# A change to a kernel

A Trainium2 kernel in raw Bass. Each change is traced through the code before it is run; then its result is given, and at the end why.

## The inputs

From the reference program:

~~~python
kernel_name = 'mk_gnn_preln_d4_gnn_r32_57c94d'
~~~

The reference program's inputs, by name, type and shape:

~~~text
x: float32 [3125, 64]
src: int32 [50000]
dst: int32 [50000]
edge_attr_16: float32 [50000, 16]
edge_attr_3: float32 [50000, 3]
edge_weight: float32 [50000]
L0_gnn_We: float32 [16, 64]
L0_gnn_be: float32 [64]
L0_gnn_W1: float32 [64, 64]
L0_gnn_b1: float32 [64]
L0_gnn_W2: float32 [64, 64]
L0_gnn_b2: float32 [64]
L2_gnn_W_node: float32 [3, 64, 64]
L2_gnn_W_e1: float32 [3, 3, 64]
L2_gnn_b_e1: float32 [3, 64]
L2_gnn_W_e2: float32 [3, 64, 64]
L2_gnn_b_e2: float32 [3, 64]
L2_gnn_Wa1: float32 [3, 131, 64]
L2_gnn_ba1: float32 [3, 64]
L2_gnn_Wa2: float32 [3, 64, 1]
L2_gnn_ba2: float32 [3, 1]
L2_gnn_bias: float32 [3, 64]
L2_gnn_ln_g: float32 [3, 64]
L2_gnn_ln_b: float32 [3, 64]
L3_gnn_W: float32 [64, 128]
L3_gnn_bn_gamma: float32 [64]
L3_gnn_bn_beta: float32 [64]
L3_gnn_bn_mean: float32 [64]
L3_gnn_bn_var: float32 [64]
~~~

## The kernel

This version passes the check below. Parts that the changes do not touch are left out, as marked.

~~~python
from contextlib import ExitStack
import concourse.bass as bass
from concourse import mybir
F32 = mybir.dt.float32
BF16 = mybir.dt.bfloat16
F16 = mybir.dt.float16
I16 = mybir.dt.int16
I32 = mybir.dt.int32
ALU = mybir.AluOpType
ACT = mybir.ActivationFunctionType
AX_X = mybir.AxisListType.X
N, E, D = 3125, 50000, 64
LO, HI = 125, 25
EP, EJ = 125, 400
DA, DB = 16, 3
T = 416
K = 4
U = 8
CH = 4
UC = U // CH
CT = K * UC
BODY = K * U
NB = T // BODY
assert NB * BODY == T and T >= E // 128 + HI
R = 4
STEPS, ALPHA = 10, 0.1
LAYERS = 3
LN_EPS = 1e-5
C = 24
C_ATT3, C_ONE, C_W, C_KEY, C_OTHER = DA, DA + DB, DA + DB + 1, DA + DB + 2, DA + DB + 3
C2, C2_KEY, C2_OTHER = 4, 0, 1
SG = 8
G2 = EJ // SG // 2
ROUND = 12582912.0
CB = 4
CG = -(-HI // CB)
CW = CB * LO
BINS = HI * CG
PER2 = 11
PER_U = (5, 6)
PER_BODY = PER2 * U // 2
STEPS_D = NB * PER_BODY
TABLE_W = 576
assert STEPS_D >= T - 1 + BINS - HI and STEPS_D <= TABLE_W and HI - (CG - 1) * CB == 1
EV = 2
EO = 4
DB0 = 6
NR = 8
GROUPS = (3, 3, 3, 3, 2, 3)
NG = len(GROUPS)
GROUP_AT = [NR + sum(GROUPS[:g]) for g in range(NG)]
assert NR + sum(GROUPS) == HI and GROUPS[-1] * CW <= HI * D
LATE_G = min(g for g in range(NG) if GROUP_AT[g] + GROUPS[g] > (CG - 2) * CB)
TURN_BANK = (6, 7, 5)
assert NR <= (CG - 2) * CB
GR, GC, GP = 4, EJ // 4, 32
CHUNKS = [4] + [8] * 12
CHUNK_AT = [sum(CHUNKS[:c]) for c in range(len(CHUNKS))]
NC_ = len(CHUNKS)
CR = max(CHUNKS)
assert sum(CHUNKS) == GC and GR * CHUNKS[0] == 2 * SG and CR * GR == 2 * 2 * SG
JR = 8
EP_L0, EP_L2, EP_L3 = 0, 1, 1 + LAYERS
AB, AP, MW = 7, 68, 96
assert (AB - 1) * AP + MW <= 512 and 4 * AB >= HI and AP > D
ACC_LAST = (HI - 1) // AB * 512 + (HI - 1) % AB * AP
QB = 4
NQ = -(-HI // QB)
def gnn_kernel(nc, x, src, dst, edge_attr_16, edge_attr_3, edge_weight,
# ... lines 70 to 72 left out
    with ExitStack() as ctx:
        def sb(name, shape, dt=F32):
            return ctx.enter_context(nc.sbuf_tensor(name, shape, dt))
        def sem(name):
            return ctx.enter_context(nc.semaphore(name))
        rows_dst = nc.dram_tensor("rows_dst", [128 * T, C], F32).ap()
        rows_src = nc.dram_tensor("rows_src", [128 * T, C2], F32).ap()
        dense = nc.dram_tensor("dense", [CG, 128, HI, CW], F32).ap()
        table = nc.dram_tensor("table", [N, D], F32).ap()
        table2 = nc.dram_tensor("table2", [N, 2 * D], F32).ap()
        pair_rows = nc.dram_tensor("pair_rows", [GR, GC, EP], F16).ap()
        dst_rows = nc.dram_tensor("dst_rows", [GR, GC, EP], F16).ap()
        steps_of = nc.dram_tensor("steps_of", [3, BINS + 1], F32).ap()
        starts = nc.dram_tensor("starts", [2, HI], F32).ap()
# ... lines 87 to 150 left out
        WORDS = 35700
# ... lines 152 to 168 left out
        TABLES = 4 * TABLE_W + BINS + 1
        KEEP_FROM = WORDS - TABLES - HI * (CG * CB)
        used[0] = KEEP_FROM
        assert KEEP_FROM % 4 == 0 and TABLE_W % 4 == 0 and PER_BODY % 4 == 0
        bank_of = carve([1, TABLE_W], I32)
        need = carve([1, TABLE_W], I32)
# ... lines 175 to 280 left out
        ps = ctx.enter_context(nc.psum_tensor("ps", [128, 8, 512], F32))
        flat = ps[:].rearrange("p b c -> p (b c)")
        def count_of(q):
            return min(QB, HI - q * QB)
        def projected_bank(q, side, width):
            return ps[0:LO, q % 3 * 2 + side, 0:QB // 2 * width].rearrange("p (j c) -> p j c", c=width)
        def projected(q, first, last, width):
            n = count_of(q)
            if n == 1:
                return ps[0:LO, q % 3 * 2, first:last].unsqueeze(1)
            return ps[0:LO, q % 3 * 2:q % 3 * 2 + 2, 0:QB // 2 * width].rearrange("p i (j c) -> p j i c", c=width)[:, :, :, first:last]
        def group_of(a, q, first=0, last=D):
            a = a[:, q * QB:q * QB + count_of(q), first:last]
            return a if count_of(q) == 1 else a.rearrange("p (j i) c -> p j i c", i=2)
        def over_group(a, q):
            return a.unsqueeze(1).to_broadcast([LO, 1, D]) if count_of(q) == 1 else a.unsqueeze(1).unsqueeze(1).to_broadcast([LO, QB // 2, 2, D])
        def turned_pairs(q):
            return ps[:, 6 + q % 2, 0:QB // 2 * 128].rearrange("p (j c) -> p j c", c=128)
        def groups_before(ph):
            return ph * NQ
        def hidden_half(side, n):
            return ps[side * D:(side + 1) * D, side, 0:n * 128].rearrange("p (j c) -> p j c", c=128)[:, :, 0:LO]
        def mlp_bank(q, side):
            return ps[0:LO, 2 + q % 2 * 2 + side, 0:QB // 2 * D].rearrange("p (j d) -> p j d", d=D)
        def mlp_out(q):
            if count_of(q) == 1:
                return ps[0:LO, 2 + q % 2 * 2, 0:D].unsqueeze(1)
            return ps[0:LO, 2 + q % 2 * 2:4 + q % 2 * 2, 0:QB // 2 * D].rearrange("p i (j d) -> p j i d", d=D)
        FB = HI // AB
        acc_full = ps[0:LO, 0:FB, 0:AB * AP].rearrange("p g (b c) -> p g b c", b=AB)
        acc_rest = ps[0:LO, FB, 0:(HI - FB * AB) * AP].rearrange("p (b c) -> p b c", c=AP)
        def in_full(a):
            return a[:, 0:FB * AB].rearrange("p (g b) d -> p g b d", g=FB)
        def in_rest(a):
            return a[:, FB * AB:HI]
        def lin(u):
            return ps[:, 4 + u % 2, 0:K * D].rearrange("p (k d) -> p k d", k=K)
        LT = 3 * D
        local_ps = ps[:, 4:6, 0:2 * LT].rearrange("p q (k s d) -> p q k s d", k=2, s=3)
        edge_ps = ps[:, 4:6, 2 * LT:2 * LT + 2 * D].rearrange("p q (k d) -> p q k d", k=2)
        def payT0(v_):
            return ps[0:K * C, 4 + v_ % 2, K * D:K * D + 128]
        def payT_ps(bank):
            return ps[0:K * C, bank, 0:128]
# ... lines 325 to 352 left out
        pay_in = [sem(f"pay_in{c}") for c in range(CH)]
        gathered = [sem(f"gathered{u}") for u in range(U)]
        slots_free = sem("slots_free")
        acc_done = sem("acc_done")
# ... lines 357 to 431 left out
        def layer_loads(l):
            a = [(wn[0:D, :], W_node[l]), (wn[D:128, :], W_node[l]), (wa1[:, 0, :], Wa1[l, D:2 * D]), (wa1[:, 1, :], Wa1[l, 0:D]),
                 (we2[0:D, 0:D], W_e2[l]), (we2[D:2 * D, D:2 * D], W_e2[l]),
                 (wa2r[:], Wa2[l].rearrange("c o -> (c o)").partition_broadcast(128)),
                 (ba2c[:], ba2[l].partition_broadcast(128)),
                 (be2r[:], b_e2[l].partition_broadcast(LO))]
            for k in range(K):
                q, f = k // 2, (k % 2) * D
                r, o = C * k + C_ATT3, C * k + C_ONE
                a += [(wz[r:r + DB, k, :], Wa1[l, 2 * D:2 * D + DB]), (wz[o:o + 1, k, :], ba1[l].unsqueeze(0)),
                      (wt[r:r + DB, q, f:f + D], W_e1[l]), (wt[o:o + 1, q, f:f + D], b_e1[l].unsqueeze(0))]
            return a
        LW = 9 + 4 * K
        def norm_loads(l):
            return [(biasr[:], bias2[l].partition_broadcast(LO)), (lngr[:], ln_g[l].partition_broadcast(LO)),
                    (lnbr[:], ln_b[l].partition_broadcast(LO))]
        def hold(eng, semaphore, value):
            eng.wait_ge(semaphore, value)
            eng.sem_inc(held, 1)
        def load_values(eng, at_, lowest, highest):
            _, values = nc.values_load_multi_w_load_instructions(
                at_, engines=(eng.engine,), min_val=lowest, max_val=highest, skip_runtime_bounds_check_because=
                "the tables are worked out from counts of edges, and every entry is within its bounds by construction")
            return values
        def load_counts(eng, at_, lowest, highest):
            _, values = nc.values_load_multi_w_load_instructions(at_, engines=(eng.engine,), min_val=lowest, max_val=highest)
            return values
        def first_step(u):
            return u // 2 * PER2 + u % 2 * PER_U[0]
        def fours(eng, tables):
            held_values = {}
            def fetch(i, u):
                lo_, hi_ = first_step(u) // 4, (first_step(u) + PER_U[u % 2] - 1) // 4
                for q in range(lo_, hi_ + 1):
                    if u == 0 or q > (first_step(u) - 1) // 4:
                        for name, (table_, lowest, highest) in tables.items():
                            values = load_values(eng, table_[0:1, bass.ds(i * PER_BODY + 4 * q, 4)], lowest, highest)
                            for k in range(4):
                                held_values[name, 4 * q + k] = values[k]
            return held_values, fetch
        def over_units(ops, turn):
            for u in range(U):
                turn(0, u, min(u, 2), True)
            with ops.Fori(1, NB - 1) as i:
                for u in range(U):
                    turn(i, u, 2, True)
            for u in range(U):
                turn(NB - 1, u, 2, u + 1 < U)
        def of(array, v):
            return array[:, v % R]
        block = ctx.enter_context(nc.Block())
        @block.sync
        def _(sp):
            sp.dma_start(key_i[:, 1, :], dst.rearrange("(p j) -> p j", p=EP)).then_inc(loaded0, 16)
            sp.dma_start(key_i[:, 0, :], src.rearrange("(p j) -> p j", p=EP)).then_inc(loaded0, 16)
            for to, frm in loads:
                sp.dma_start(to, frm).then_inc(loaded, 16)
            sp.dma_start(wgt, edge_weight.rearrange("(p j) -> p j", p=EP)).then_inc(at_loaded, 16)
            sp.wait_ge(keys_copied, 2)
            for s, to in enumerate((pair_rows, dst_rows)):
                sp.dma_start(to.rearrange("g r e -> r g e"),
                             turned_keys[:, s, :].rearrange("r (g e) -> r g e", g=GR)).then_inc(keys_out, 16)
            sp.wait_ge(keys_out, 16 * 2)
            def load_pairs(c):
                r0, n = CHUNK_AT[c], CHUNKS[c]
                sp.dma_start(pair_in[:, c % 2, :, 0:n * EP],
                             pair_rows[:, r0:r0 + n, :].rearrange("g r e -> g (r e)").partition_broadcast(EP)).then_inc(pair_loaded[c % 2], 16)
            def load_dsts(m):
                r0, n = CHUNK_AT[m % NC_], CHUNKS[m % NC_]
                for g in range(GR):
                    sp.dma_start(dst_in[GP * g:GP * (g + 1), m % 2, 0:n * EP],
                                 dst_rows[g, r0:r0 + n, :].rearrange("r e -> (r e)").partition_broadcast(GP)).then_inc(dst_loaded[m % 2], 16)
            for c in range(2):
                load_pairs(c)
                load_dsts(c)
            sp.wait_ge(consts, 2)
            by_part = rows_dst.rearrange("(p t) c -> p t c", p=128)
            for i in range(8):
                n = T // 8
                sp.dma_start(by_part[:, i * n:(i + 1) * n, :], fill).then_inc(filled, 16)
            sp.dma_start(at16, edge_attr_16.rearrange("(p j) c -> p j c", p=EP)).then_inc(at16_loaded, 16)
            sp.dma_start(at3, edge_attr_3.rearrange("(p j) c -> p j c", p=EP)).then_inc(at_loaded, 16)
            for c in range(2, NC_):
                sp.wait_ge(compared, GR * sum(CHUNKS[0:c - 1]))
                load_pairs(c)
                sp.wait_ge(oneT_ready, c - 1)
                load_dsts(c)
            for to, frm in block_loads:
                sp.dma_start(to, frm).then_inc(loaded, 16)
            for i in range(4):
                n = T // 4
                sp.dma_start(rows_src.rearrange("(p t) c -> p t c", p=128)[:, i * n:(i + 1) * n, :], fill2).then_inc(src_filled, 16)
            for m in range(NC_, 2 * NC_):
                sp.wait_ge(oneT_ready, m - 1)
                load_dsts(m)
            sp.wait_ge(starts_made, 1)
            for x in range(3):
                sp.dma_start(steps_of[x, 1:BINS + 1].rearrange("(d g) -> d g", d=HI), step_of_bin[:, x, :]).then_inc(starts_out, 16)
            for x in range(3):
                sp.dma_start(steps_of[x:x + 1, 0:1], zero).then_inc(starts_out, 16)
            sp.dma_start(starts[0].unsqueeze(1), d_start[0:HI, :]).then_inc(starts_out, 16)
            sp.dma_start(starts[1].unsqueeze(0), start_of[0:1, :]).then_inc(starts_out, 16)
            sp.wait_ge(starts_out, 16 * 8)
            for h, (b0, n) in enumerate(((0, LO), (LO, BINS - LO))):
                for x, first in enumerate((1, 1, 1, 0, 0)):
                    sp.dma_start(bin_col[0:n, 2 * x + h:2 * x + h + 1],
                                 steps_of[(0, 1, 2, 1, 2)[x], first + b0:first + b0 + n].unsqueeze(1)).then_inc(starts_in, 16)
            for x in range(2):
                sp.dma_start(start_col[0:HI, x:x + 1], starts[x].unsqueeze(1)).then_inc(starts_in, 16)
            sp.dma_start(bin_end_f[:, 0:BINS - 1], steps_of[0:1, 2:BINS + 1]).then_inc(starts_in, 16)
            def write_projected(to, frm, ph):
                for q in range(NQ):
                    sp.wait_ge(proj_read, groups_before(ph) + (q + 2))
                    bl = slice(q * QB, q * QB + count_of(q))
                    for p in (slice(0, 112), slice(112, LO)):
                        sp.dma_start(to[p, bl], frm[p, bl]).then_inc(table_in, 16)
            def write_table(to, frm, n):
                sp.wait_ge(node_ready, n + 1)
                for p in (slice(0, 112), slice(112, LO)):
                    sp.dma_start(to[p], frm[p]).then_inc(table_in, 16)
            def stream(ep, frm, to):
                view = frm.rearrange("(p t) c -> p t c", p=128)
                with sp.Fori(0, NB) as i:
                    m = ep * NB + i
                    for c in range(CH):
                        sp.wait_ge(slots_free, m * U + (c + 1) * UC)
                        sp.dma_start(to[:, c, :, :], view[:, bass.ds(i * BODY + c * CT, CT), :]).then_inc(pay_in[c], 16)
            table_sb = table.rearrange("(p h) d -> p h d", p=LO)
            table2_sb = table2.rearrange("(p h) d -> p h d", p=LO)
            write_table(table_sb, hs[:], EP_L0)
            for h in range(2):
                sp.wait_ge(scattered[h], 16 * SG * G2)
            sp.wait_ge(blk_ready, 1)
            quarter = T // 4
            for i in range(4):
                ts = slice(i * quarter, (i + 1) * quarter)
                sp.dma_start(all_rows[:, ts, :], by_part[:, ts, :]).then_inc(all_in, 16)
            stream(EP_L0, rows_dst, pay)
            sp.wait_ge(acc_done, 1)
            for g in range(EO):
                sp.wait_ge(ev_out[g], 16 * (1 + len(range(g, BINS, EO))))
            for c in range(CG - 1):
                sp.dma_start(kept[:, c], dense[c, :, 0:NR, :]).then_inc(kept_in, 16)
            sp.dma_start(kept_last, dense[CG - 1, :, :, 0:LO]).then_inc(kept_in, 16)
            sp.wait_ge(layer1_start, 1)
            with sp.Fori(0, STEPS) as s:
                with sp.Fori(0, CG - 1) as c:
                    for g in range(NG):
                        sp.wait_ge(slot_used, (s * (CG - 1) + c) * NG + (g + 1))
                        if g == NG - 1:
                            sp.wait_ge(last_slot_free, 1)
                        sp.dma_start(slots[g], dense[bass.ds(c, 1), :, GROUP_AT[g]:GROUP_AT[g] + GROUPS[g], :].rearrange(
                            "o p b w -> (o p) b w")).then_inc(slot_in[g], 16)
            for l in range(LAYERS):
                sp.wait_ge(acc_done, l + EP_L2)
                for to, frm in layer_loads(l):
                    sp.dma_start(to, frm).then_inc(layer_w, 16)
                sp.wait_ge(layer_w_free, l + 1)
                for to, frm in norm_loads(l):
                    sp.dma_start(to, frm).then_inc(norm_w, 16)
                write_projected(table2_sb, tab2, l + 1)
                stream(l + EP_L2, rows_dst, pay)
            write_projected(table_sb, t1[:], LAYERS + 1)
            for h in range(2):
                sp.wait_ge(scattered[h], 2 * 16 * SG * G2)
            stream(EP_L3, rows_src, pay2)
            sp.wait_ge(node_ready, EP_L3 + 2)
            sp.dma_start(out.rearrange("(p h) d -> p h d", p=LO), xs[:]).then_inc(out_done, 16)
            sp.wait_ge(out_done, 16)
        @block.gpsimd
        def _(pool):
            nc.gpsimd.iota(iota_row[:], [[1, 128]], base=0, channel_multiplier=0, allow_small_or_imprecise_dtypes=True)
            nc.gpsimd.iota(iota_p[:], [[0, 1]], base=0, channel_multiplier=1, allow_small_or_imprecise_dtypes=True)
            nc.gpsimd.iota(iota_t, [[1, TABLE_W]], base=0, channel_multiplier=0, allow_small_or_imprecise_dtypes=True)
            nc.gpsimd.iota(iota_d, [[0, GR], [1, GP]], base=0, channel_multiplier=0, allow_small_or_imprecise_dtypes=True)
            nc.gpsimd.iota(iota_g, [[1, GR], [0, GP]], base=0, channel_multiplier=0, allow_small_or_imprecise_dtypes=True)
            nc.gpsimd.memset(earlier[:, :, 0:1], 0.0)
            nc.gpsimd.memset(one_each[:], 1.0)
            nc.gpsimd.memset(all_d[:], 1.0)
            nc.gpsimd.memset(zero[:], 0.0)
            nc.gpsimd.memset(bin_col[:], 0.0)
            pool.drain()
            pool.sem_inc(consts, 1)
            nc.gpsimd.memset(stage[:, :, :, 0:C_ONE], 0.0)
            nc.gpsimd.memset(stage[:, :, :, C_ONE:C_ONE + 1], 1.0)
            nc.gpsimd.memset(stage[:, :, :, C_ONE + 1:C], 0.0)
            nc.gpsimd.memset(wl0[:], 0.0)
            nc.gpsimd.memset(wz[:], 0.0)
            nc.gpsimd.memset(wt[:], 0.0)
            nc.gpsimd.memset(we2[:], 0.0)
            nc.gpsimd.memset(floors[:, 0:LAYERS - 1], 0.0)
            nc.gpsimd.memset(floors[:, LAYERS - 1:LAYERS], -3.0e38)
            nc.gpsimd.memset(fill[:, :, 0:C_KEY], 0.0)
            nc.gpsimd.memset(fill[:, :, C_KEY:C_KEY + 1], -1.0)
            nc.gpsimd.memset(fill[:, :, C_KEY + 1:C], 0.0)
            nc.gpsimd.memset(fill2[:, :, C2_KEY:C2_KEY + 1], -1.0)
            nc.gpsimd.memset(fill2[:, :, C2_KEY + 1:C2], 0.0)
            pool.drain()
            pool.sem_inc(consts, 1)
            def scatter(n, to, copies, places, width, other=None):
                def prepare(i, h, wait):
                    js = bass.ds((i * 2 + h) * SG, SG)
                    if wait:
                        hold(pool, scattered[h], (i + n * G2) * (16 * SG))
                    for lo_c, hi_c, part in copies:
                        if hi_c is None and lo_c == other:
                            nc.gpsimd.tensor_copy(stage[:, h, :, lo_c].bitcast(I32), part[:, js])
                        elif hi_c is None:
                            nc.gpsimd.tensor_copy(stage[:, h, :, lo_c], part[:, js])
                        else:
                            nc.gpsimd.tensor_copy(stage[:, h, :, lo_c:hi_c], part[:, js, 0:hi_c - lo_c])
                    nc.gpsimd.tensor_copy(stage_at[:, h, :], places[:, js]).then_inc(staged, 1)
                def send(h, columns):
                    for j in columns:
                        nc.gpsimd.indirect_dma_start(
                            to, bass.IndirectOffsetOnAxis(ap=stage_at[:, h, j:j + 1], axis=0),
                            stage[:, h, j, 0:width], None).then_inc(scattered[h], 16)
                def two_groups(i, first, last):
                    for h in range(2):
                        hold(pool, staged, (i + n * G2) * 2 + (h + 1))
                        send(h, range(SG // 2))
                        if h == 0:
                            prepare(i, 1, not first)
                        elif not last:
                            prepare(i + 1, 0, True)
                        send(h, range(SG // 2, SG))
                prepare(0, 0, n > 0)
                two_groups(0, n == 0, False)
                with pool.Fori(1, G2 - 1) as i:
                    two_groups(i, False, False)
                two_groups(G2 - 1, False, True)
            def scatter_dst():
                for q in range(2 * G2):
                    h, j0 = q % 2, q * SG
                    pool.wait_ge(staged, q + 1)
                    pool.wait_ge(placed, next(c for c in range(NC_) if j0 + SG <= GR * (CHUNK_AT[c] + CHUNKS[c])) + 1)
                    for j in range(SG):
                        nc.gpsimd.indirect_dma_start(
                            rows_dst, bass.IndirectOffsetOnAxis(ap=pos_dst[:, j0 + j:j0 + j + 1], axis=0),
                            stage[:, h, j, :], None).then_inc(scattered[h], 16)
            def gather(ep, p, c_other, frm, width):
                hold(pool, table_in, 32 * (NQ * ep + 1))
                with pool.Fori(0, NB) as i:
                    m = ep * NB + i
                    for c in range(CH):
                        pool.wait_ge(pay_in[c], 16 * (m + 1))
                        hold(pool, slots_free, m * U + (c + 1) * UC)
                        for u in range(c * U // CH, (c + 1) * U // CH):
                            for k in range(K):
                                j = (u * K + k) % CT
                                nc.gpsimd.indirect_dma_start(
                                    rows[:, u, k, 0:width], None, frm,
                                    bass.IndirectOffsetOnAxis(ap=p[:, c, j, c_other:c_other + 1].bitcast(I32), axis=0)).then_inc(gathered[u], 16)
            pool.wait_ge(filled, 16 * 8)
            scatter_dst()
            gather(EP_L0, pay, C_OTHER, table, D)
            pool.wait_ge(src_filled, 16 * 4)
            pool.wait_ge(made_rows, 1)
            pool.wait_ge(placed, 2 * NC_)
            scatter(1, rows_src, [(C2_KEY, None, lo_src[:]), (C2_OTHER, None, dst_f[:])], pos_src[:], C2, C2_OTHER)
            for l in range(LAYERS):
                gather(l + EP_L2, pay, C_OTHER, table2, 2 * D)
            gather(EP_L3, pay2, C2_OTHER, table, D)
        @block.vector
        def _(v):
            done = [0]
            def link(ins):
                done[0] += 1
                ins.then_inc(dve_step, 1)
                v.wait_ge(dve_step, done[0])
            def steps(loop, count, index):
                start, n = done[0], [0]
                def link_in(ins):
                    n[0] += 1
                    ins.then_inc(dve_step, 1)
                    v.wait_ge(dve_step, index * count + (start + n[0]))
                return link_in
            def over_d(a):
                return a.unsqueeze(2).to_broadcast([LO, HI, D])
            def over_hi(a):
                return a.unsqueeze(1).to_broadcast([LO, HI, D])
            sqrts = [0]
            def layer_norm(link, frm, to, tmp, n):
                link(nc.vector.tensor_reduce(mean[:], frm, AX_X, ALU.add))
                link(nc.vector.tensor_scalar(mean[:], mean[:], 1.0 / D, None, ALU.mult))
                link(nc.vector.tensor_tensor(to, frm, over_d(mean[:]), ALU.subtract))
                link(nc.vector.tensor_tensor(tmp, to, to, ALU.mult))
                link(nc.vector.tensor_reduce(var[:], tmp, AX_X, ALU.add))
                nc.vector.tensor_scalar(var[:], var[:], 1.0 / D, LN_EPS, ALU.mult, ALU.add).then_inc(sqrt_in, 1)
                v.wait_ge(sqrt_out, n + 1)
                link(nc.vector.reciprocal(rstd[:], rstd[:]))
                link(nc.vector.tensor_tensor(to, to, over_d(rstd[:]), ALU.mult))
            LN_LINKS = 7
            v.sem_inc(proj_read, 1)
            v.sem_inc(layer_w_free, 1)
            v.sem_inc(turned_read, 1)
            v.wait_ge(consts, 1)
            nc.vector.memset(ones_b[:], 1.0)
            nc.vector.memset(zeros[:], 0.0)
            nc.vector.memset(zeros_b[:], 0.0)
            nc.vector.tensor_copy(iota_row_b[:], iota_row[:])
            nc.vector.tensor_copy(iota_col_h[:], iota_t[:, 0:CW])
            nc.vector.tensor_scalar(ident_b[:], iota_row[:], iota_p[:, 0:1], None, ALU.is_equal)
            nc.vector.tensor_scalar(tri, iota_row[0:EP, 0:EP], iota_p[0:EP, 0:1], None, ALU.is_lt)
            link(nc.vector.tensor_scalar(ident[:], iota_row[:], iota_p[:, 0:1], None, ALU.is_equal))
            v.sem_inc(dve_consts, 1)
            v.wait_ge(loaded0, 16 * 2)
            link(nc.vector.tensor_copy(key, key_i))
            link(nc.vector.tensor_scalar(ta, key, 1.0 / HI, -0.48, ALU.mult, ALU.add))
            link(nc.vector.tensor_scalar(ta, ta, ROUND, None, ALU.add))
            link(nc.vector.tensor_scalar(lo, ta, -ROUND, None, ALU.add))
            link(nc.vector.scalar_tensor_tensor(hi, lo, -float(HI), key, ALU.mult, ALU.add))
            v.sem_inc(lo_ready, 1)
            nc.vector.tensor_copy(hib, hi)
            link(nc.vector.scalar_tensor_tensor(pair, hi[:, 1, :], float(HI), hi[:, 0, :], ALU.mult, ALU.add))
            v.sem_inc(keys_ready, 1)
            for q in range(4):
                js = slice(q * GC, (q + 1) * GC)
                if q >= 2:
                    v.wait_ge(counted, (GC * (q - 1) + 20 * GR - 1) // (20 * GR))
                nc.vector.tensor_tensor(dst_one[:, q % 2], hib[:, 1, js].unsqueeze(2).to_broadcast([EP, GC, GP]),
                                        iota_row_b[0:EP, 0:GP].unsqueeze(1).to_broadcast([EP, GC, GP]), ALU.is_equal)
                nc.vector.tensor_tensor(src_one[:, js, :], hib[:, 0, js].unsqueeze(2).to_broadcast([EP, GC, HI]),
                                        iota_row_b[0:EP, 0:HI].unsqueeze(1).to_broadcast([EP, GC, HI]),
                                        ALU.is_equal).then_inc(ones_made, 1)
            link(nc.vector.tensor_scalar(g_of[:], iota_p[:], 1.0 / GP, -(0.5 - 0.5 / GP), ALU.mult, ALU.add))
            link(nc.vector.tensor_scalar(g_of[:], g_of[:], ROUND, None, ALU.add))
            link(nc.vector.tensor_scalar(g_of[:], g_of[:], -ROUND, None, ALU.add))
            link(nc.vector.scalar_tensor_tensor(p32[:], g_of[:], -float(GP), iota_p[:], ALU.mult, ALU.add))
            nc.vector.tensor_scalar(same_d, iota_d, p32[:, 0:1], None, ALU.is_equal)
            link(nc.vector.tensor_scalar(d_before, iota_d[0:HI, :], p32[0:HI, 0:1], None, ALU.is_gt))
            link(nc.vector.scalar_tensor_tensor(earlier_g, iota_g, g_of[:, 0:1], same_d, ALU.is_gt, ALU.mult))
            done_tiles = [0]
            def compare(upto):
                for j in range(done_tiles[0], upto):
                    r, g = divmod(j, GR)
                    c = next(x for x in range(NC_) if r < CHUNK_AT[x] + CHUNKS[x])
                    if r == CHUNK_AT[c] and g == 0:
                        v.wait_ge(pair_loaded[c % 2], 16 * (c // 2 + 1))
                    if j % (JR // 2) == 0 and j >= JR:
                        v.wait_ge(compared, j - JR // 2)
                    at = (r - CHUNK_AT[c]) * EP
                    nc.vector.scalar_tensor_tensor(junk[:, j % JR, :], pair_in[:, c % 2, g, at:at + EP], pair[:, j:j + 1], tri,
                                                   ALU.is_equal, ALU.mult, accum_out=in_tile[:, j:j + 1]).then_inc(compared, 1)
                done_tiles[0] = max(done_tiles[0], upto)
            def whole_tiles(to, count):
                link(nc.vector.tensor_scalar(to, count, 1.0 / 128, 0.5 - 1.0 / 256, ALU.mult, ALU.add))
                link(nc.vector.tensor_scalar(to, to, ROUND, None, ALU.add))
                link(nc.vector.tensor_scalar(to, to, -ROUND, 1.0, ALU.add, ALU.max))
            compare(GR * CHUNKS[0])
            v.wait_ge(counts_out, GC // 20)
            flat_earlier = earlier.rearrange("p s r -> p (s r)")
            link(nc.vector.tensor_tensor_scan(flat_earlier, ones_b[:, 0:1].to_broadcast([128, HI * (GC + 1)]), flat_earlier, 0.0,
                                              ALU.mult, ALU.add))
            nc.vector.tensor_tensor(here, earlier[:, :, GC], earlier[:, :, 0], ALU.subtract).then_inc(here_ready, 1)
            compare(GR * CHUNKS[0] + 8)
            v.wait_ge(summed, 1)
            s7 = ps[:, 7, :]
            nc.vector.tensor_tensor(below, s7[:, HI:2 * HI], earlier[:, :, 0], ALU.subtract)
            link(nc.vector.tensor_copy(total, s7[:, 0:HI]))
            link(nc.vector.tensor_reduce(row_end, total, AX_X, ALU.add))
            whole_tiles(row_tiles, row_end)
            v.sem_inc(here_ready, 1)
            link(nc.vector.tensor_tensor_scan(ends[:, 1, :], one_each, total, 0.0, ALU.mult, ALU.add))
            link(nc.vector.tensor_tensor(base[:, 0, :], ends[:, 1, :], total, ALU.subtract))
            compare(GR * CHUNKS[0] + 16)
            v.wait_ge(summed, 2)
            nc.vector.tensor_copy(col_sums, s7[:, 2 * HI:4 * HI].rearrange("p (x s) -> p x s", x=2))
            link(nc.vector.tensor_copy(d_start, s7[:, 4 * HI:4 * HI + 1]))
            link(nc.vector.tensor_scalar(row_end_128, d_start, 128.0, None, ALU.mult))
            link(nc.vector.tensor_copy(bin_from, base[0:HI, 0, 0::CB]))
            link(nc.vector.scalar_tensor_tensor(base[:, 0, :], base[:, 0, :], row_end_128[:, 0:1], below, ALU.add, ALU.add))
            def look_up(m):
                c = m % NC_
                r0, n = CHUNK_AT[c], CHUNKS[c]
                if m >= 2:
                    v.wait_ge(looked_up, m - 1)
                v.wait_ge(dst_loaded[m % 2], 16 * GR * (m // 2 + 1))
                nc.vector.tensor_scalar(dst_oneT[:, m % 2, 0:n * EP], dst_in[:, m % 2, 0:n * EP], p32[:, 0:1], None,
                                        ALU.is_equal).then_inc(oneT_ready, 1)
                nc.vector.tensor_tensor(looked[:, m % 2, :, 0:n], earlier[:, :, r0:r0 + n],
                                        base[:, m // NC_, :].unsqueeze(2).to_broadcast([128, HI, n]), ALU.add).then_inc(looked_ready, 1)
            def place(order, to):
                look_up(order * NC_)
                for c in range(NC_):
                    m = order * NC_ + c
                    r0, n = CHUNK_AT[c], CHUNKS[c]
                    if order == 0:
                        compare(GR * (r0 + n))
                        v.wait_ge(compared, GR * (r0 + n))
                    if c + 1 < NC_:
                        look_up(m + 1)
                    js = slice(GR * r0, GR * (r0 + n))
                    v.wait_ge(looked_up, m + 1)
                    found = ps[0:EP, m % 2 * GR:(m % 2 + 1) * GR, 0:n * HI].rearrange("p g (r s) -> p g r s", r=n)
                    mine = src_one[:, js, :].rearrange("p (r g) s -> p g r s", g=GR)
                    kept_ = prod[:, 0:GR * n, :].rearrange("p (g r) s -> p g r s", g=GR)
                    pos_c, tq = pos[:, js], ta[:, 0, js]
                    for g in range(GR):
                        ins = nc.vector.tensor_tensor(kept_[:, g], found[:, g], mine[:, g], ALU.mult)
                    link(ins)
                    link(nc.vector.tensor_reduce(pos_c.rearrange("p (r g) -> p g r", g=GR), kept_, AX_X, ALU.add))
                    link(nc.vector.tensor_tensor(pos_c, pos_c, in_tile[:, js], ALU.add))
                    link(nc.vector.tensor_scalar(tq, pos_c, 1.0 / 128, -(0.5 - 1.0 / 256), ALU.mult, ALU.add))
                    link(nc.vector.tensor_scalar(tq, tq, ROUND, None, ALU.add))
                    link(nc.vector.tensor_scalar(tq, tq, -ROUND, None, ALU.add))
                    link(nc.vector.scalar_tensor_tensor(pos_c, tq, -128.0, pos_c, ALU.mult, ALU.add))
                    nc.vector.scalar_tensor_tensor(to[:, js], pos_c, float(T), tq, ALU.mult, ALU.add).then_inc(placed, 1)
            place(0, pos_dst)
            whole_tiles(tiles, col_sums[:, 0, :])
            link(nc.vector.tensor_tensor_scan(ends[:, 0, :], one_each, tiles, 0.0, ALU.mult, ALU.add))
            link(nc.vector.tensor_tensor(start_of, ends[:, 0, :], tiles, ALU.subtract))
            link(nc.vector.scalar_tensor_tensor(base[:, 1, :], start_of, 128.0, col_sums[:, 1, :], ALU.mult, ALU.add))
            link(nc.vector.tensor_tensor(base[:, 1, :], base[:, 1, :], below, ALU.add))
            place(1, pos_src[:])
            v.wait_ge(loaded, 16 * (len(loads) + len(block_loads)))
            layer_norm(link, xs[:], t1[:], t2[:], 0)
            nc.vector.tensor_scalar(hs[:], t1[:], 0.0, None, ALU.max).then_inc(node_ready, 1)
            link(nc.vector.tensor_tensor(xs[:], xs[:], over_hi(b2r[:]), ALU.add))
            nc.vector.tensor_scalar(bnc[:, 1:2], bnc[:, 1:2], LN_EPS, None, ALU.add)
            nc.vector.tensor_scalar(bnr[:, 3, :], bnr[:, 3, :], LN_EPS, None, ALU.add).then_inc(bn_var_ready, 1)
            v.wait_ge(bn_root_ready, 1)
            link(nc.vector.reciprocal(bnc[:, 1:2], bnc[:, 1:2]))
            link(nc.vector.reciprocal(bnr[:, 3, :], bnr[:, 3, :]))
            link(nc.vector.tensor_tensor(bnc[:, 0:1], bnc[:, 0:1], bnc[:, 1:2], ALU.mult))
            link(nc.vector.tensor_tensor(bnr[:, 0, :], bnr[:, 0, :], bnr[:, 3, :], ALU.mult))
            link(nc.vector.tensor_tensor(bnr[:, 2, :], bnr[:, 2, :], bnr[:, 0, :], ALU.mult))
            link(nc.vector.tensor_tensor(bnr[:, 1, :], bnr[:, 1, :], bnr[:, 2, :], ALU.subtract))
            link(nc.vector.tensor_tensor(w3d[:, 0], w3s[:, 0:D].unsqueeze(1).to_broadcast([D, 2, D]),
                                         w3s[:, D:2 * D].unsqueeze(1).to_broadcast([D, 2, D]), ALU.subtract))
            link(nc.vector.tensor_scalar(w3d[:, 0], w3d[:, 0], bnc[:, 0:1], None, ALU.mult))
            nc.vector.tensor_scalar(w3d[:, 1], w3s[:, D:2 * D].unsqueeze(1).to_broadcast([D, 2, D]), bnc[:, 0:1], None,
                                    ALU.mult).then_inc(w3_ready, 1)
            v.wait_ge(w3_turned, 1)
            link(nc.vector.tensor_copy(w3T[:], ps[:, 7, 0:2 * D]))
            def down(to, frm):
                link(nc.vector.tensor_scalar(to, frm, 1.0 / 128, -(0.5 - 1.0 / 256), ALU.mult, ALU.add))
                link(nc.vector.tensor_scalar(to, to, ROUND, None, ALU.add))
                link(nc.vector.tensor_scalar(to, to, -ROUND, None, ALU.add))
            nc.vector.tensor_scalar(bin_to[:, 0:CG - 1], bin_from[:, 1:CG], -1.0, None, ALU.add)
            nc.vector.tensor_scalar(last_tile, row_tiles[0:HI, :], -1.0, None, ALU.add)
            link(nc.vector.tensor_scalar(bin_to[:, CG - 1:CG], row_end[0:HI, :], -1.0, None, ALU.add))
            down(bin_from, bin_from)
            down(bin_to, bin_to)
            link(nc.vector.tensor_scalar(bin_from, bin_from, last_tile[:, 0:1], None, ALU.min))
            link(nc.vector.tensor_tensor(bin_to, bin_to, bin_from, ALU.max))
            link(nc.vector.tensor_tensor(bin_steps, bin_to, bin_from, ALU.subtract))
            link(nc.vector.tensor_scalar(bin_steps, bin_steps, 1.0, None, ALU.add))
            nc.vector.tensor_tensor_scan(bin_incl, one_each[0:HI, 0:CG], bin_steps, 0.0, ALU.mult, ALU.add).then_inc(here_ready, 1)
            v.wait_ge(here_ready, 3)
# ... lines 882 to 895 left out
            def step_sums(x):
                return ps[0:1, 2 * x:2 * x + 2, 0:TABLE_W // 2]
# ... lines 898 to 970 left out
            def by_two(a):
                return a.rearrange("p (q k) d -> p q k d", q=2)
            def add_local_rows(m, v_, n1, edge):
                v.wait_ge(lin_ready, m * U + (v_ + 1))
                v.wait_ge(gathered[v_ % U], 16 * K * (m + 1))
                to, at_ = (1, D) if edge else (0, 0)
                sums = by_two(of(s1, v_)[:, to])
                nc.vector.tensor_tensor(sums, local_ps[:, :, :, 0], by_two(rows[:, v_ % U, :, at_:at_ + D]), ALU.add).then_inc(add_a, 1)
                if edge:
                    nc.vector.tensor_tensor(by_two(of(s1, v_)[:, 0]), edge_ps, by_two(rows[:, v_ % U, :, 0:D]), ALU.add)
                v.wait_ge(add_a, n1 + 1)
                nc.vector.tensor_tensor(sums, sums, local_ps[:, :, :, 1], ALU.add).then_inc(add_b, 1)
                v.wait_ge(add_b, n1 + 1)
                nc.vector.tensor_tensor(sums, sums, local_ps[:, :, :, 2], ALU.add).then_inc(sum_ready, 1)
            v.wait_ge(pay_in[0], 16)
            link(nc.vector.memset(msg, 0.0))
            def turn_keys(i, v_):
                v.wait_ge(tr_ready, i * U + (v_ + 1))
                nc.vector.tensor_copy(of(payT, v_), payT0(v_)).then_inc(payT_ready, 1)
# ... lines 990 to 1016 left out
            def take_turned(q):
                n = count_of(q)
                rows_ = slice(0, min(n, 2) * D)
                pairs_ = slice(0, (n + 1) // 2)
                v.wait_ge(stT_done, q + 1)
                if q >= 2:
                    v.wait_ge(mlp_done, q - 1)
                nc.vector.tensor_copy(hTs[rows_, q % 2, pairs_, 0:LO], turned_pairs(q)[rows_, pairs_, 0:LO]).then_inc(hT_ready, 1)
# ... lines 1025 to 1048 left out
            def next_h(n, bank, first, count, h, h_next):
                bl = bass.ds(first, count)
                sums = ps[0:LO, bank, 0:count * 2 * D].rearrange("p (k c) -> p k c", k=count)
                v.wait_ge(turned, n + 3)
                nc.vector.tensor_tensor(t2[:, bl, :], h[:, bl, :], sums[:, :, 0:D], ALU.add).then_inc(dve_step, 1)
                v.wait_ge(dve_step, n * 2 + (start + 1))
                nc.vector.tensor_tensor(t2[:, bl, :], t2[:, bl, :], sums[:, :, D:2 * D], ALU.add).then_inc(turned_read, 1)
                v.wait_ge(turned_read, n + 2)
                nc.vector.tensor_tensor(kept_sums[:, 0:count, :], t2[:, bl, :], keep[:, bl].unsqueeze(2).to_broadcast([LO, count, D]),
                                        ALU.mult).then_inc(dve_step, 1)
                v.wait_ge(dve_step, n * 2 + (start + 2))
                nc.vector.tensor_tensor(h_next[:, bl, :], kept_sums[:, 0:count, :], fs[:, bl, :], ALU.add).then_inc(h_ready, 1)
# ... lines 1061 to 1073 left out
            COUNT = 9 + LN_LINKS
            for l in range(LAYERS):
                ln = [0]
                lstart = done[0]
                def lk(ins):
                    ln[0] += 1
                    ins.then_inc(dve_step, 1)
                    v.wait_ge(dve_step, l * COUNT + (lstart + ln[0]))
                v.wait_ge(layer_w, 16 * LW * (l + 1))
                lk(nc.vector.tensor_copy(floor[:], floors[:, bass.ds(l, 1)]))
                v.sem_inc(hs_ready, 1)
                hold(v, table_in, 32 * (NQ * l + 1))
                for q in range(NQ):
                    v.wait_ge(proj_done, groups_before(l + 1) + (q + 2))
# ... lines 1088 to 1098 left out
                def message(m, v_, n1):
                    v.wait_ge(att_ready, n1 + 1)
                    nc.vector.tensor_tensor(of(msg, v_)[:, :, 0:D], of(s1, v_)[:, 0], of(att, v_).unsqueeze(2).to_broadcast([128, K, D]),
                                            ALU.mult).then_inc(msg_ready, 1)
# ... lines 1103 to 1118 left out
                message((l + EP_L2) * NB + (NB - 1), U - 1, l * (NB * U) + (NB * U - 1))
                hold(v, norm_w, 16 * 3 * (l + 1))
                v.wait_ge(acc_done, l + EP_L2 + 1)
                nc.vector.tensor_tensor(in_full(t1), acc_full[:, :, :, 0:D],
# ... lines 1123 to 1149 left out
            def turn3(i, u, before, more):
                m = i + EP_L3 * NB
                if before == 0:
                    one_hots(m, u, pay2, C2_KEY, False, True)
                if more:
                    one_hots(m, u + 1, pay2, C2_KEY, False, True)
                add_local_rows(m, u, (i + LAYERS * NB) * U + u, False)
# ... lines 1157 to 1161 left out
        def _(a):
            def root(to, frm, n):
                a.wait_ge(sqrt_in, n + 1)
                nc.scalar.activation(to, frm, ACT.Sqrt).then_inc(sqrt_out, 1)
# ... lines 1166 to 1179 left out
            def stage_rows(q):
                h, js = q % 2, slice(q * SG, (q + 1) * SG)
                if q >= 2:
                    a.wait_ge(scattered[h], q // 2 * (16 * SG))
                nc.scalar.copy(stage[:, h, :, 0:DA], at16[:, js, :])
                nc.scalar.copy(stage[:, h, :, C_ATT3:C_ATT3 + DB], at3[:, js, :])
                nc.scalar.copy(stage[:, h, :, C_W], wgt[:, js])
                nc.scalar.copy(stage[:, h, :, C_KEY], lo[:, 1, js])
                nc.scalar.copy(stage[:, h, :, C_OTHER].bitcast(I32), key_i[:, 0, js]).then_inc(staged, 1)
# ... lines 1189 to 1199 left out
            def evict(d, c, at_col, q, g, end):
# ... lines 1201 to 1203 left out
                a.wait_ge(ev_out[slot], c * (16 * CB * CG // EO) + 16 * (q // EO + 1))
                hold(a, built, end)
                for r in range(blocks):
                    ins = nc.scalar.activation(ev[:, slot, r * LO:(r + 1) * LO], ps[:, bank, r * LO:(r + 1) * LO], ACT.Copy,
# ... lines 1208 to 1213 left out
            def ends_of(d):
                return load_counts(a, bin_end[0:1, bass.ds(d * CG, CG)], PER2 + 1, PER2 + STEPS_D)
# ... lines 1216 to 1224 left out
            def payload(m, v_, bank):
                a.wait_ge(slots_free, m * U + (v_ + U - R + 1))
                a.wait_ge(tr_ready, m * U + (v_ + 1))
                nc.scalar.copy(of(payT, v_), payT_ps(bank)).then_inc(payT_ready, 1)
            def take_turned(ph):
                for q in range(NQ):
                    n = count_of(q)
                    rows_ = slice(0, min(n, 2) * D)
                    pairs_ = slice(0, (n + 1) // 2)
                    a.wait_ge(stT_done, groups_before(ph) + (q + 1))
                    a.wait_ge(proj_done, groups_before(ph) + q)
                    nc.scalar.copy(hTs[rows_, q % 2, pairs_, 0:LO], turned_pairs(q)[rows_, pairs_, 0:LO]).then_inc(hT_ready, 1)
# ... lines 1237 to 1247 left out
            def take(n, to, frm):
                a.wait_ge(turned, n + 1)
                nc.scalar.copy(to, frm).then_inc(oT_ready, 1)
# ... lines 1251 to 1268 left out
                    def prepare(v_):
                        payload(m, v_, 6)
                        n1 = (l * NB + i) * U + v_
                        a.wait_ge(hid_done, n1 + 1)
                        nc.scalar.activation(of(hid, v_), hid_ps, ACT.Relu).then_inc(hid_ready, 1)
                        a.wait_ge(ohT_done, n1 + 1)
                        nc.scalar.copy(of(ohT, v_), ohT_ps).then_inc(ohT_ready, 1)
# ... lines 1276 to 1287 left out
            def turn3(i, u, before, more):
                m = i + EP_L3 * NB
                def prepare(v_):
                    a.wait_ge(slots_free, m * U + (v_ + U - R + 1))
                    a.wait_ge(ohT_done, (i + LAYERS * NB) * U + (v_ + 1))
                    nc.scalar.copy(of(ohT, v_), ohT_ps).then_inc(ohT_ready, 1)
                if before == 0:
                    prepare(u)
                if more:
                    prepare(u + 1)
                a.wait_ge(sum_ready, m * U + (u + 1))
                nc.scalar.activation(of(msg, u)[:, :, 0:D], of(s1, u)[:, 0], ACT.Silu).then_inc(msg_ready, 1)
            over_units(a, turn3)
        @block.tensor
        def _(pe):
            def mm(to, lhsT, rhs, start=True, stop=True):
                return nc.tensor.matmul(to, lhsT, rhs, start=start, stop=stop, skip_group_check=True)
# ... lines 1305 to 1358 left out
            def load4(at_, lowest, highest):
                return load_values(pe, at_, lowest, highest)
            step_at, fetch_steps = fours(pe, {"bank": (bank_of, DB0 * 512, (DB0 + EV - 1) * 512), "need": (need, 1, BINS)})
            at_least_one = pe.alloc_register("at_least_one")
            def dense_steps(i, u):
# ... lines 1364 to 1366 left out
                for k in range(PER_U[u % 2]):
                    slot = (first + k) % PER2
                    pe.reg_alu(at_least_one, step_at["need", first + k], 1, ALU.max)
                    hold(pe, bank_free, at_least_one)
                    pe.wait_ge(op_ready, i * PER_BODY + (first + k + 1))
                    for part in range(3):
# ... lines 1373 to 1376 left out
            def clear(ep):
                if not (isinstance(ep, int) and ep == 0):
                    pe.wait_ge(acc_read, ep)
                for b in range(FB + 1):
                    ins = mm(ps[:, b, :], zeros_b[:, 0:128], zeros_b[:], stop=False)
                return ins
            def finish_pass():
                mm(ps[:, FB, :], zeros_b[:, 0:128], zeros_b[:], start=False).then_inc(acc_done, 1)
            def load_unit(table_, side, i, v_, highest):
                return load4(table_[0:1, side, bass.ds(i * BODY + v_ * K, K)], 0, highest)
            def turn_payload(m, v_, to):
                c = v_ % U // UC
                if v_ % UC == 0:
                    pe.wait_ge(pay_in[c], 16 * (m + (v_ // U + 1)))
                j = v_ * K % CT
                nc.tensor.transpose(to, pay[:, c, j:j + K, :].rearrange("p k c -> p (k c)"), ident[:]).then_inc(tr_ready, 1)
            def sum_up(i, m, v_, side):
                offs = load_unit(acc_at, side, i, v_, ACC_LAST)
                pe.wait_ge(oh_ready, m * U + (v_ + 1))
                pe.wait_ge(msg_ready, m * U + (v_ + 1))
                for k in range(K):
                    ins = mm(flat[:, bass.ds(offs[k], MW)], of(oh, v_)[:, k, :], of(msg, v_)[:, k, :], start=False, stop=False)
                ins.then_inc(slots_free, 1)
            clear(0).then_inc(slots_free, U)
            def turn0(i, u, before, more):
# ... lines 1402 to 1408 left out
                mm(ps[:, 4 + u % 2, 0:K * D], of(payT, u), wl0[:].rearrange("p k d -> p (k d)"))
                pe.wait_ge(gathered[u], 16 * K * (i + 1))
                mm(lin(u), ident[:], rows[:, u, :, 0:D], start=False).then_inc(lin_ready, 1)
                if before == 2:
# ... lines 1413 to 1419 left out
            def turn_pairs(q):
                for j in range((count_of(q) + 1) // 2):
                    n = min(2, count_of(q) - 2 * j)
                    b0 = q * QB + 2 * j
                    ins = nc.tensor.transpose(turned_pairs(q)[0:n * D, j, 0:LO],
                                              hs[:, b0:b0 + n, :].rearrange("p i d -> p (i d)"), ident[0:LO, 0:LO])
                ins.then_inc(stT_done, 1)
            def second_product(q):
                pe.wait_ge(uT_ready, q + 1)
                if q >= 2:
                    pe.wait_ge(proj_read, q)
                for k in range(count_of(q)):
                    half = slice(k % 2 * D, (k % 2 + 1) * D)
                    ins = mm(mlp_bank(q, k % 2)[:, k // 2, :], uTs[half, q % 2, k // 2, 0:LO], w2s[half, :])
                ins.then_inc(proj_done, 1)
# ... lines 1435 to 1453 left out
            def times(bank, h, b, bin_, width, half, first, last):
                return mm(ps[half * D:(half + 1) * D, bank, 0:width], h[:, b, :], bin_, start=first, stop=last)
            def turn(n, bank, frm, count):
                pe.wait_ge(oT_ready, n + 1)
                pe.wait_ge(turned_read, n)
                for k in range(count):
                    ins = nc.tensor.transpose(ps[0:LO, bank, k * 128:(k + 1) * 128], frm[:, k * LO:(k + 1) * LO], ident[:])
                ins.then_inc(turned, 1)
            for s in range(STEPS):
                h = (hs, hs2)[s % 2]
                for c in range(CG - 1):
                    if c == 0:
                        pe.wait_ge(h_ready, (s + 1) * CG - 2)
                    for g in range(NG):
                        if c == 0 and g == LATE_G:
                            pe.wait_ge(h_ready, (s + 1) * CG)
                        pe.wait_ge(slot_in[g], (s * (CG - 1) + c + 1) * 16)
# ... lines 1471 to 1476 left out
                        ins.then_inc(slot_used, 1)
                        if g == 0 and c == 0 and s:
                            turn(s * CG - 1, TURN_BANK[2], oT_last, 1)
                        if g == 1 and c:
                            turn(s * CG + c - 1, TURN_BANK[(c - 1) % 2], oT[:, (c - 1) % 2, :], CB)
                for b in range(HI):
# ... lines 1483 to 1488 left out
            def project(ph, w, width):
                turn_pairs(0)
                turn_pairs(1)
                for q in range(NQ):
                    hold(pe, hT_ready, groups_before(ph) + (q + 1))
                    if q + 2 < NQ:
                        turn_pairs(q + 2)
                    hold(pe, proj_read, groups_before(ph) + (q - 1))
                    for k in range(count_of(q)):
                        half = slice(k % 2 * D, (k % 2 + 1) * D)
                        ins = mm(projected_bank(q, k % 2, width)[:, k // 2, :], hTs[half, q % 2, k // 2, 0:LO], w[half, 0:width])
                    ins.then_inc(proj_done, 1)
            def turn_one_hots(m, v_):
                pe.wait_ge(oh_ready, m * U + (v_ + 1))
                for k in range(K):
                    ins = nc.tensor.transpose(ohT_ps[:, k, :], of(ohb, v_)[:, k, :], ident_b[:])
                ins.then_inc(ohT_done, 1)
            def add_local(v_, offs):
                table_rows = local_b.rearrange("p h s d -> p (h s d)")
                for k in range(K):
                    ins = mm(ps[:, 4 + k // 2, k % 2 * LT:(k % 2 + 1) * LT], ohT[0:LO, v_ % R, k, :],
                             table_rows[:, bass.ds(offs[k], LT)], start=k % 2 == 0)
                return ins
            for l in range(LAYERS):
                hold(pe, layer_w, 16 * LW * (l + 1))
                nc.tensor.transpose(ps[0:D, 7, 0:2 * D], wn[:], ident[:]).then_inc(w_mm, 1)
                hold(pe, w_prep, 2 * l + 1)
                mm(ps[:, 7, 128:128 + 2 * D], wnT[:].rearrange("p i d -> p (i d)"), wa1[:].rearrange("p s d -> p (s d)")).then_inc(w_mm, 1)
                hold(pe, w_prep, 2 * l + 2)
                hold(pe, hs_ready, l + 2)
                project(l + 1, wcat, 3 * D)
                hold(pe, proj_read, groups_before(l + 2) + 1)
                clear(l + EP_L2)
                hold(pe, local_ready, l + 1)
                def turn2(i, u, before, more):
                    m = (l + EP_L2) * NB + i
                    n1 = (l * NB + i) * U + u
                    def hidden(v_):
                        pe.wait_ge(payT_ready, m * U + (v_ + 1))
                        for q in range(K // 2):
                            ins = mm(hid_ps[:, q, :], wt[:, q, :], of(payT, v_))
                        ins.then_inc(hid_done, 1)
                        turn_one_hots(m, v_)
# ... lines 1532 to 1558 left out
            def turn3(i, u, before, more):
                m = i + EP_L3 * NB
                offs = load_unit(tab_at, 0, i, u, (HI - 1) * LT)
                if before == 0:
                    turn_one_hots(m, u)
                pe.wait_ge(ohT_ready, (i + LAYERS * NB) * U + (u + 1))
                pe.wait_ge(sum_ready, m * U + u)
                add_local(u, offs).then_inc(lin_ready, 1)
                if more:
                    turn_one_hots(m, u + 1)
                if before == 2:
                    sum_up(i, m, u - 2, 0)
# ... lines 1571 to 1574 left out
_INS = ['x', 'src', 'dst', 'edge_attr_16', 'edge_attr_3', 'edge_weight',
# ... lines 1576 to 1579 left out
_OUTS = [((N, D), 'float32')]
def kernel(**inputs):
# ... lines 1582 to 1587 left out
    for name in _INS:
        a = _np.ascontiguousarray(inputs[name])
        arrays[f"in_{name}_dram"] = a
        args.append(nc.dram_tensor(f"in_{name}_dram", a.shape, _mybir.dt.from_np(a.dtype), kind="ExternalInput").ap())
    for i, (shape, dtype) in enumerate(_OUTS):
        dt = _mybir.dt.from_np(_np.dtype(dtype))
        args.append(nc.dram_tensor(f"out_{i}_dram", shape, dt, kind="ExternalOutput").ap())
# ... lines 1595 to 1599 left out
~~~

## The check

Each version is built for the chip and then run in the instruction-level simulator with its race detector on. The run must end, and the outputs must be finite and agree with the reference within bounds. A version can fail by a data race, a semaphore race, a deadlock, NaN or inf, wrong values, a read of memory that it has not written, or a refusal by the build. The simulator fills memory that was never written with NaN and refuses most reads of bytes that still belong to an earlier tile.

## Change 1, to the kernel above

~~~diff
--- before.py
+++ after.py
@@ -678,6 +678,8 @@
                         hold(pool, slots_free, m * U + (c + 1) * UC)
                         for u in range(c * U // CH, (c + 1) * U // CH):
                             for k in range(K):
+                                if u and k == 2:
+                                    hold(pool, gathered[u - 1], 16 * K * (m + 1))
                                 j = (u * K + k) % CT
                                 nc.gpsimd.indirect_dma_start(
                                     rows[:, u, k, 0:width], None, frm,
~~~

### Trace

1. The diff has one hunk, in `gather` on the gpsimd engine. Before the third indirect load (k == 2) of each unit u from 1 to 7, it adds `hold(pool, gathered[u - 1], 16 * K * (m + 1))`. It touches semaphores `gathered[0]` to `gathered[6]` (a wait) and `held` (an increment). No buffer, bank, shape or index changes.

2. Constants: T = 416 and BODY = K * U = 32, so NB = 13. CH = 4 gives UC = 2, so chunk c covers u = 2c and 2c + 1. The guard `if u and k == 2` uses Python integers, so it is decided when the program is built: seven holds per trip and none for u = 0.

3. Is the threshold reachable? Each unit issues K = 4 loads with `.then_inc(gathered[u], 16)`, which is 64 per trip. First trip, ep = 0 and i = 0: m = 0 and the threshold is 64. At u = 1, k = 2, all four loads of u = 0 have been issued, so `gathered[0]` climbs to 64. Middle trip, i = 6: 64 * 7 = 448, and seven trips have issued 448. Last trip of ep 0: 64 * 13 = 832, which matches.

4. Do later passes keep the count? Gathers run with ep = EP_L0 = 0, then l + EP_L2 = 1, 2, 3, then EP_L3 = 4. Each adds 13 * 64 = 832. At ep 4, i = 12: m = 64, the threshold is 4160, and 65 trips have issued 4160. The values fit with no gap, and no other printed line increments `gathered`.

5. Can the hold cross a chunk boundary into loads not yet issued? At u = 2 the loop is in c = 1 and waits on `gathered[1]`, whose four loads went out under c = 0. At u = 7 it waits on `gathered[6]`, issued in the same chunk. The awaited loads always precede the hold in Pool's program.

6. Could the awaited loads themselves be stuck? The Trainium skill's DMA page states that DMA engines do not wait on semaphores; waits happen on the issuing sequencer. Once issued, unit u - 1 lands without help from PE, DVE or the remaining loads of u. Pool's wait therefore ends whatever the other engines do.

7. Can the delay close a cycle? PE waits for `gathered[u]` at 64 * (m + 1), then raises `slots_free` through `sum_up`. Pool waits on `slots_free` at m * U + (c + 1) * UC before each chunk, as before. The new hold depends only on loads already past that gate, so it adds no edge from Pool to PE or DVE. The loads k = 2, 3 of u are merely issued later. No cycle forms.

8. Is it a semaphore race? DMA increments are sixteen separate +1 writes, and loads in flight on one semaphore can mix their counts. Here the threshold is the sum of everything issued on `gathered[u - 1]`, so only full completion of all four meets it. The next trip's increments on that semaphore come after this hold in Pool's order, so they cannot fill the count early. The existing readers in DVE and PE use the same threshold and lose nothing.

9. What about `held`? `hold` adds `sem_inc(held, 1)`, and it is already raised by Pool, PE, DVE and ACT. No printed line waits on it. The addition is 7 * 65 = 455 increments. Any reader in the omitted parts is not visible; `evict` and turn bodies show holds only as waits followed by that increment.

10. Memory: `rows[:, u, k, 0:width]` keeps its gate on `slots_free`, and the offsets in `p[:, c, j, ...]` keep `pay_in[c]`. Could the stream overwrite `pay` while k = 2, 3 are delayed? The stream waits for `slots_free` at m * U + (c + 1) * UC; slots for those units are freed only after PE has consumed sums that need `gathered[u]` complete, delayed loads included. No overwrite is exposed.

11. Build legality: `wait_ge` with a register expression in m already occurs in this loop, as `16 * (m + 1)` and the `slots_free` value. One further expression, 64 * (m + 1), is shared by all seven holds. Register demand grows slightly; the Trainium skill does not say the register count, and the printed loop is small.

12. Weighing: no fault was found. The riskiest addition is Pool waiting on its own loads in mid-unit. It is closed by `.then_inc(gathered[u], 16)` on four loads issued earlier, totalling exactly the threshold. The data moved is unchanged and only overlap is lost. The forecast is that the version passes.

Verdict before the run: it passes the check (chance of passing: 95 in 100).

### Result

The version passed the check. It also gave the right result on a Trainium2 chip.

## Why change 1 passed

A near version failed with a semaphore race:

~~~text
SemaphoreRace: Pool (I-2166) waits for semaphore $132 gathered0 >= 32, which can be met by Pool (I-2149) (incremented it to 16), Pool (I-2152) (incremented it to 32) and also by Pool (I-2155) (incremented it to 48), Pool (I-2158) (incremented it to 64): on hardware the wait may pass after either.
~~~

From that version to this one:

~~~diff
--- before.py
+++ after.py
@@ -679,6 +679,6 @@
                         for u in range(c * U // CH, (c + 1) * U // CH):
                             for k in range(K):
-                                if u and k % 2 == 0:
-                                    hold(pool, gathered[u - 1], 16 * (K * m + (k + 2)))
+                                if u and k == 2:
+                                    hold(pool, gathered[u - 1], 16 * K * (m + 1))
                                 j = (u * K + k) % CT
                                 nc.gpsimd.indirect_dma_start(
~~~

The easiest place to break is the count that the new `hold` asks for. At `u = 1, k = 2`, all four loads of unit 0 are already issued, each with `.then_inc(gathered[u], 16)`. The threshold `16 * K * (m + 1)` is 64 for m = 0, exactly their sum. Only the completion of all four meets it. The next trip's increments of that semaphore stand after this hold in Pool's program, so they cannot fill the count early.

The near version held at k = 0 as well, with `16 * (K * m + (k + 2))`. That is 32 for m = 0, while four loads were in flight on `gathered0`. Its message names those four, reaching 16, 32, 48 and 64, and says the wait may pass after either pair. At k = 2 its formula gives 64, the same value as here, so the edit removes only the partial wait.

The rule comes from the message and agrees with the skill's DMA page: engines finish independently, and an intermediate total does not tell which bytes landed. No cycle forms, because the awaited loads precede the hold and DMA engines do not wait on semaphores. Thresholds keep pace through the last trip: m = 64 asks for 4160, and 65 trips issue 4160. The chip run gave the right result.

The trace in hindsight. The forecast was right. Step 8 decided it: the threshold is "the sum of everything issued on `gathered[u - 1]`", with step 3 showing that the count is reachable. Step 9 is wrong in one phrase: "`evict` and turn bodies show holds". No printed turn body contains a `hold` call; the printed ones are in places such as `evict`, `dense_steps`, `gather` and `project`. Step 7 is also too broad in saying that PE waits for `gathered[u]`: the only printed PE wait on it is in `turn0`, with `16 * K * (i + 1)`. In the last pass PE's `turn3` reaches `gathered` through `sum_ready`, which DVE raises after its own wait in `add_local_rows`. Its conclusion that no cycle forms still stands. Its 455 added increments recount correctly as 7 * 65. Step 9 also left open a reader of `held` in omitted lines, and step 11 left register demand open. The pass settles that the build accepts the code and that the checker reports no fault from either; the chip run returned the right result.

To carry over. When a wait is added on a DMA semaphore, compare its threshold with the total of all increments issued on that semaphore before the wait. A smaller value while several DMAs are in flight identifies none of them, unless the increments it leaves out are ordered after those it counts, whereas the full total does, provided that later increments are ordered after the wait or after the increments it counted.
